# A change to a kernel

A Trainium2 kernel in raw Bass. Each change is traced through the code before it is run; then its result is given, and at the end why.

## The inputs

From the reference program:

~~~python
kernel_name = 'mk_perceiver_d2_seqx_r2_c17fb3'
~~~

The reference program's inputs, by name, type and shape:

~~~text
x: float32 [16, 64, 512]
ctx_1024: float32 [16, 512, 512]
mask_Bx1x1xS2_fk0: float32 [16, 1, 1, 512]
L0_xattn_Wq: float32 [512, 512]
L0_xattn_bq: float32 [512]
L0_xattn_Wk: float32 [512, 512]
L0_xattn_bk: float32 [512]
L0_xattn_Wv: float32 [512, 512]
L0_xattn_bv: float32 [512]
L0_xattn_Wo: float32 [512, 512]
L0_xattn_bo: float32 [512]
L0_attn_key: float32 [4, 512, 512]
L0_attn_value: float32 [4, 512, 512]
L0_attn_time_maa_x: float32 [512]
L0_attn_time_maa_w: float32 [512]
L0_attn_time_maa_k: float32 [512]
L0_attn_time_maa_v: float32 [512]
L0_attn_time_maa_r: float32 [512]
L0_attn_time_maa_w1: float32 [512, 128]
L0_attn_time_maa_w2: float32 [4, 32, 512]
L0_attn_time_decay: float32 [512]
L0_attn_time_decay_w1: float32 [512, 64]
L0_attn_time_decay_w2: float32 [64, 512]
L0_attn_time_faaaa: float32 [8, 64]
L0_attn_W_r: float32 [512, 512]
L0_attn_W_k: float32 [512, 512]
L0_attn_W_v: float32 [512, 512]
L0_attn_W_o: float32 [512, 512]
L0_attn_ln_w: float32 [512]
L0_attn_ln_b: float32 [512]
L0_ffn_w_gate: float32 [1408, 512]
L0_ffn_w_up: float32 [1408, 512]
L0_ffn_w_down: float32 [512, 1408]
L1_attn_q_Wv: float32 [8, 64, 64]
L1_attn_q_Wr: float32 [7, 64, 64]
L1_attn_q_Wl: float32 [7, 64, 64]
L1_attn_q_b: float32 [512]
L1_attn_k_Wv: float32 [8, 64, 64]
L1_attn_k_Wr: float32 [7, 64, 64]
L1_attn_k_Wl: float32 [7, 64, 64]
L1_attn_k_b: float32 [512]
L1_attn_v_Wv: float32 [8, 64, 64]
L1_attn_v_Wr: float32 [7, 64, 64]
L1_attn_v_Wl: float32 [7, 64, 64]
L1_attn_v_b: float32 [512]
L1_attn_o_Wv: float32 [8, 64, 64]
L1_attn_o_Wr: float32 [7, 64, 64]
L1_attn_o_Wl: float32 [7, 64, 64]
L1_attn_o_b: float32 [512]
L1_ffn_w_gate: float32 [2048, 512]
L1_ffn_w_up: float32 [2048, 512]
L1_ffn_w_down: float32 [512, 2048]
~~~

## The kernel

This version passes the check below. Parts that the changes do not touch are left out, as marked.

~~~python
import itertools
import numpy as np
import concourse.bass as bass
from concourse import mybir
F32 = mybir.dt.float32
BF16 = mybir.dt.bfloat16
I32 = mybir.dt.int32
F32R = mybir.dt.float32r
ALU = mybir.AluOpType
ACT = mybir.ActivationFunctionType
AX = mybir.AxisListType
P = 128
B, T, D = 16, 64, 512
KEYS = 512
TOK = B * T
TILES = TOK // P
CH = D // P
HEADS = 16
HD = D // HEADS
PAIRS = HEADS // 2
# ... lines 21 to 34 left out
        self.nc, self.top, self.end, self.at = nc, start, end, {}
    def __call__(self, name, shape, dt, size=4):
        n = int(np.prod(shape[1:])) * size
        at = self.top
        self.top += -(-n // 64) * 64
        assert self.top <= self.end, (name, self.top - self.end)
        self.at[name] = at
# ... lines 42 to 47 left out
    def take(self, name):
        self.taken.append(self.nc.alloc_semaphore(name))
        return self.taken[-1]
# ... lines 51 to 62 left out
        src = d.ins[name]
        src = src.rearrange("(a n) -> a n", a=1) if len(src.shape) == 1 else src.rearrange("h n -> (h n)").rearrange("(a n) -> a n", a=1)
# ... lines 65 to 110 left out
WEIGHT_PIECE = WEIGHT_ROW // 8
STEPS_A_SLOT = 5
# ... lines 113 to 120 left out
    for _ in range(n):
# ... lines 122 to 131 left out
            def _(sp):
                loads(sp)
# ... lines 134 to 156 left out
        def _(act):
            act.wait_ge(var_eps, 1)
            nc.scalar.activation(g.rstd[:, 1, :], g.rstd[:, 0, :], ACT.Sqrt).then_inc(std_done, 1)
            for t in range(TILES):
                if t not in VECTOR_TILES:
                    act.wait_ge(turned, t + 1)
                    to, bank = rows_of(t)
                    nc.scalar.activation(to, bank, ACT.Copy, scale=scale).then_inc(copied, 1)
# ... lines 165 to 185 left out
    summed, done, turned = s("query_summed"), s("query_done"), s("first_turned")
# ... lines 187 to 196 left out
        def _(sp):
            load_constants(sp, g, d, w)
        @block.gpsimd
        def _(pool):
            nc.gpsimd.memset(w.ones[:, :], 1.0).then_inc(w.ones_done, 1)
            for i, (weight, lower) in enumerate(((w.Wk, w.lower_k), (w.Wv, w.lower_v))):
                pool.wait_ge(w.upper_done, i + 1)
                nc.gpsimd.tensor_tensor(lower[:, :, :], weight[:, :, :], w.raw_upper[i], ALU.subtract).then_inc(w.lower_done, 1)
            for c in range(CH):
                pool.wait_ge(w.whole_ready, c + 1)
                nc.gpsimd.dma_start(d.ctxT[0, :, c, :], w.whole[c % 2][:, :]).then_inc(w.whole_stored[c % 2], 16)
# ... lines 208 to 359 left out
def projected_attention(nc, g, d, w):
# ... lines 361 to 367 left out
    ones_done, mean_done, round_step, round_done = w.ones_done, s_("mean_done"), s_("round_step"), s_("round_done")
# ... lines 369 to 376 left out
    score, pv, work = g.bank[0:4], g.bank[4], g.bank[5:8]
# ... lines 378 to 384 left out
    def emptied(what, b, i):
        if what == "out":
            return x_done, 2 * b + i + 1
        if what == "mean":
            return mean_done, 1
        return {"turn": whole_ready, "key": key_ready, "value": value_ready}[what], CH * b + i + 1
    with nc.Block() as block:
# ... lines 392 to 475 left out
            def turn(b, c):
                if b >= B:
                    return
                if c == 0:
                    pe.wait_ge(ctx_loaded[b % 2], 16 * (b // 2 + 1))
                bank, full = bank_for("turn", b, c)
                for kc in range(KC):
                    last = nc.tensor.transpose(bank[:, kc * P:(kc + 1) * P], w.ctx[b % 2][:, kc, c * P:(c + 1) * P], g.ident[:, :])
                last.then_inc(full, 1)
# ... lines 485 to 668 left out
        def _(dve):
# ... lines 670 to 700 left out
            def finish_heads(b):
                dve.wait_ge(sums_ready, b + 1)
                heads = w.headsT[:, :, b % 2 * T:(b % 2 + 1) * T]
                nc.vector.tensor_tensor(heads, pv[:, 0:256].rearrange("p (c n) -> p c n", c=CH), heads,
                                        ALU.mult).then_inc(heads_done, 1)
            def add_out(t, j):
                cols = slice(j * 256, (j + 1) * 256)
                bank, full, count = filled("out", t, j)
                if j == 0:
                    dve.wait_ge(bias_added, t + 1)
                dve.wait_ge(full, count)
                nc.vector.tensor_tensor(g.X[:, t, cols], g.X[:, t, cols], bank[:, 0:256], ALU.add).then_inc(x_done, 1)
            def quantising(b, s):
                it, k0 = b // 2, (b % 2 * 3 + s) * STEPS_A_SLOT
# ... lines 715 to 734 left out
            def rounding(n):
                part = w.abs_piece[:, :]
# ... lines 737 to 752 left out
            def moments(t):
# ... lines 754 to 831 left out
def cross_attention(nc, g, d, w, loads, zeros):
# ... lines 833 to 848 left out
    with nc.Block() as block:
        @block.sync
        def _(sp):
            context_loads(d, w, (2, 3))(sp)
            for b in range(B):
                if b + 3 < B:
                    sp.wait_ge(score_full, 2 * (b + 1))
                    sp.dma_start(w.KT[b % 3][:, :, :], d.ctxT[b + 3]).then_inc(keys_loaded[b % 3], 16)
                if b + 4 < B:
                    sp.wait_ge(half_full, 2 * b + 2)
                    sp.dma_start(w.ctx[b % 4][:, :, :], ctx_dram[b + 4]).then_inc(ctx_loaded[b % 4], 16)
            loads(sp)
        @block.gpsimd
        def _(pool):
            nc.gpsimd.memset(w.zeros[:, :], 0.0).then_inc(zeroed, 1)
            pool.wait_ge(zeroed, 1)
            zeros(pool)
            pool.wait_ge(g.band_zeroed, 2)
            for t in range(TILES):
                pool.wait_ge(heads_done, 2 * t + 2)
                nc.gpsimd.tensor_tensor(g.X[:, t, :], g.X[:, t, :], w.heads[t % 2][:, :], ALU.add).then_inc(x_done, 1)
        @block.tensor
        def _(pe):
            def scores(k):
# ... lines 873 to 877 left out
                for e in range(2):
                    c = 2 * half + e
                    for r in range(4):
                        rows = slice(32 * r, 32 * r + 32)
# ... lines 882 to 951 left out
        def _(act):
# ... lines 953 to 957 left out
            def turned_copy(k, r):
                act.wait_ge(probt_full, 4 * k + r + 1)
                if r == 0 and k > 1:
                    act.wait_ge(half_full, k - 1)
                nc.scalar.activation(turned(k, r)[:, :], probt[(4 * k + r) % 3][:, :], ACT.Copy).then_inc(scalar_copied, 1)
# ... lines 963 to 990 left out
        def _(dve):
# ... lines 992 to 999 left out
            def turned_copy(k, r):
                dve.wait_ge(probt_full, 4 * k + r + 1)
                if k > 1:
                    dve.wait_ge(half_full, k - 1)
                nc.vector.tensor_copy(turned(k, r)[:, :], probt[(4 * k + r) % 3][:, :]).then_inc(vector_copied, 1)
            def finish_heads(b):
# ... lines 1006 to 1014 left out
                for e in range(2):
                    rows = slice(e * T, (e + 1) * T)
# ... lines 1017 to 1021 left out
            def moments(t):
# ... lines 1023 to 1031 left out
            def early_normalise():
# ... lines 1033 to 1035 left out
                for t in range(EARLY_TILES):
                    nc.vector.tensor_scalar(g.XN[:, t, :], g.X[:, t, :], g.mean_var[:, t, 0:1], g.rstd[:, 2, t:t + 1],
                                            ALU.subtract, ALU.mult).then_inc(normed, 1)
# ... lines 1039 to 1051 left out
            nc.vector.tensor_scalar(g.XN[:, final, :], g.X[:, final, :], g.mean_var[:, final, 0:1], g.rstd[:, 2, final:TILES],
                                    ALU.subtract, ALU.mult).then_inc(last_normed, 1)
# ... lines 1054 to 1067 left out
MIX, DECAY_LORA = 32, 64
WHEADS, WHD = 8, 64
WKV_EPS = 0.00064
def time_mix_loads(nc, g, d, w):
    take = lambda name: g.sems.take(f"tmix_{name}_loaded")
    w.masks_loaded, w.lora_loaded, w.mix_loaded, w.decay_loaded = take("masks"), take("lora"), take("mix"), take("decay")
    w.product_loaded = {n: take(n) for n in "kvro"}
    def loads(sp):
# ... lines 1076 to 1078 left out
        sp.dma_start(w.W_k[:, :, :], chunked(d.ins['L0_attn_W_k'])).then_inc(w.product_loaded["k"], 16)
        for i in range(2):
            part = slice(i * DECAY_LORA, (i + 1) * DECAY_LORA)
            sp.dma_start(w.decay_w1[:, :, part], chunked(d.ins['L0_attn_time_decay_w1'])).then_inc(w.decay_loaded, 16)
            sp.dma_start(w.decay_w2[part, :], d.ins['L0_attn_time_decay_w2']).then_inc(w.decay_loaded, 16)
        for n, to in (("v", w.W_v), ("r", w.W_r), ("o", w.W_o)):
            sp.dma_start(to[:, :, :], chunked(d.ins[f'L0_attn_W_{n}'])).then_inc(w.product_loaded[n], 16)
# ... lines 1086 to 1094 stand in the diff
    normed, rows_turned, rows_copied = s("normed"), s("rows_turned"), s("rows_copied")
# ... lines 1096 to 1105 stand in the diff
            loads(sp)
        @block.gpsimd
        def _(pool):
            def add_x(f, j):
                c, tok = place(j)
                pool.wait_ge(mix_scaled[f], j + 1)
                nc.gpsimd.tensor_tensor(w.mixed[f][:, c, tok], w.mixed[f][:, c, tok], g.XNT[:, c, tok],
                                        ALU.add).then_inc(mix_done[f], 1)
            for j in range(8):
                for f in (2, 3):
                    add_x(f, j)
        @block.vector
        def _(dve):
# ... lines 1119 to 1131 left out
            def normalise(t):
                nc.vector.tensor_scalar(g.XN[:, t, :], g.X[:, t, :], g.mean_var[:, t, 0:1], g.rstd[:, 2, t:t + 1],
                                        ALU.subtract, ALU.mult).then_inc(normed, 1)
            def shift(j):
                c, tok = place(j)
# ... lines 1137 to 1139 left out
                nc.vector.tensor_tensor(xx[:, :, 1:T], x[:, :, 0:T - 1], x[:, :, 1:T], ALU.subtract).then_inc(shifted, 1)
                nc.vector.tensor_scalar(xx[:, :, 0], x[:, :, 0], -1.0, None, ALU.mult).then_inc(shifted, 1)
                dve.wait_ge(shifted, 2 * j + 2)
                nc.vector.scalar_tensor_tensor(w.mixed[0][:, c, tok], w.XX[:, c, tok], g.columns[:, c, 2:3],
                                               g.XNT[:, c, tok], ALU.mult, ALU.add).then_inc(lora_in, 1)
            def scale_mix(f, j):
                c, tok = place(j)
                dve.wait_ge(mix_full[f], j + 1)
                nc.vector.scalar_tensor_tensor(w.mixed[f][:, c, tok], bank_of_mix(f, j)[:, :], g.columns[:, c, 3 + f:4 + f],
                                               w.XX[:, c, tok], ALU.add, ALU.mult).then_inc(mix_scaled[f], 1)
            def add_x(f, j):
                c, tok = place(j)
# ... lines 1152 to 1157 stand in the diff
            for t in range(4, 6):
                normalise(t)
            for j in range(4):
                shift(j)
            normalise(6)
            last_rstd()
            normalise(TILES - 1)
# ... lines 1165 to 1172 left out
                add_x(0, j)
                shift(4 + j)
            dve.wait_ge(lora_full, 2)
            for j in range(4, 8):
                for f in (2, 3, 0, 1):
# ... lines 1178 to 1188 stand in the diff
            def turn_rows(t):
                pe.wait_ge(normed, t + 1)
                for c in range(CH):
                    last = nc.tensor.transpose(g.bank[t][:, c * P:(c + 1) * P], g.XN[:, t, c * P:(c + 1) * P], g.ident[:, :])
                last.then_inc(rows_turned, 1)
            def lora(half):
                for kc in range(CH):
                    pe.wait_ge(lora_in, CH * half + kc + 1)
                    last = nc.tensor.matmul(lora_bank[:, :], w.maa_w1[:, kc, :],
                                            w.mixed[0][:, kc, half * 512:(half + 1) * 512],
                                            start=kc == 0, stop=kc == CH - 1)
                last.then_inc(lora_full, 1)
            def mix(f, j):
                c, tok = place(j)
                if j > 0 and not (f == 1 and j < CH):
                    pe.wait_ge(mix_scaled[f], j)
                rows = slice(f * MIX, (f + 1) * MIX)
                nc.tensor.matmul(bank_of_mix(f, j)[:, :], w.maa_w2[rows, c * P:(c + 1) * P], w.loraT[rows, tok],
                                 start=True, stop=True).then_inc(mix_full[f], 1)
            def turned_out(name, f, weight, j):
                c, tok = place(j)
                pe.wait_ge(mix_done[f], 4 * (j // CH) + 4)
                product(f"{name}{j}", [(weight[:, kc, c * P:(c + 1) * P], w.mixed[f][:, kc, tok]) for kc in range(CH)])
            def value(t):
                pe.wait_ge(mix_done[2], 4 * (t // 4) + 4)
                product(f"v{t}", [(w.mixed[2][:, kc, t * P:(t + 1) * P], w.W_v[:, kc, :]) for kc in range(CH)])
            def low_decay(half):
                tok = slice(half * 512, (half + 1) * 512)
# ... lines 1217 to 1227 stand in the diff
            keep_running(nc, g, g.bank[7], 2)
            pe.wait_ge(w.lora_loaded, 16)
            pe.wait_ge(rows_copied, 1)
            lora(0)
            turn_rows(6)
# ... lines 1233 to 1239 left out
            for f in (0, 2, 3):
                pe.wait_ge(mix_scaled[1], f + 1)
                mix(f, 0)
            pe.wait_ge(w.product_loaded["k"], 16)
# ... lines 1244 to 1252 left out
            pe.wait_ge(mix_scaled[0], 4)
# ... lines 1254 to 1256 left out
            pe.wait_ge(w.product_loaded["v"], 16)
            for j in range(4, 6):
                for f in (2, 3, 0, 1):
                    mix(f, j)
                value(j - 4)
            for j in range(6, 8):
                for f in (2, 3, 0, 1):
                    mix(f, j)
                value(j - 4)
            pe.wait_ge(w.product_loaded["r"], 16)
# ... lines 1267 to 1279 stand in the diff
                act.wait_ge(proj_full, USE[name] + 1)
                return bank_of(name)[:, :]
# ... lines 1282 to 1296 stand in the diff
            def receptance(j):
                c, tok = place(j)
                bank = ready(f"r{j}")
                nc.scalar.activation(w.XX[:, c, tok], bank, ACT.Copy, scale=g.columns[:, c, 8:9]).then_inc(bonus, 1)
                nc.scalar.activation(w.rT[:, c, tok], bank, ACT.Copy).then_inc(proj_done, 1)
# ... lines 1302 to 1304 left out
            def copy_rows(t):
                act.wait_ge(rows_turned, t + 1)
                nc.scalar.activation(g.XNT[:, :, t * P:(t + 1) * P], g.bank[t][:, :].rearrange("p (c n) -> p c n", c=CH),
                                     ACT.Copy).then_inc(rows_copied, 1)
# ... lines 1309 to 1314 left out
            lora_tanh(0)
            copy_rows(6)
            copy_rows(7)
            for j in range(4):
                key(j)
# ... lines 1320 to 1329 stand in the diff
                receptance(j)
            low_decay(1)
# ... lines 1332 to 1339 stand in the diff
                receptance(j)
# ... lines 1341 to 1386 stand in the diff
                        last = nc.tensor.matmul(g.bank[t][rows, h * WHD:(h + 1) * WHD], w.AT[rows, t, h * T:(h + 1) * T],
                                                g.XN[rows, t, h * WHD:(h + 1) * WHD], start=True, stop=True)
                last.then_inc(y_full, 1)
            def turn(t):
                pe.wait_ge(normed, t + 1)
                for c in range(CH):
                    last = nc.tensor.transpose(g.bank[t][:, c * P:(c + 1) * P], w.y[:, t, c * P:(c + 1) * P], g.ident[:, :])
                last.then_inc(turned, 1)
            def out_product(t):
                pe.wait_ge(turned_copied, CH * (t + 1))
                for kc in range(CH):
# ... lines 1398 to 1416 stand in the diff
            def turned_copy(t):
                act.wait_ge(turned, t + 1)
# ... lines 1419 to 1469 stand in the diff
                dve.wait_ge(var_done, t + 1)
                nc.vector.tensor_scalar(w.moments[:, 0, t, :], w.moments[:, 0, t, :], 1.0 / WHD, WKV_EPS, ALU.mult,
                                        ALU.add).then_inc(var_eps, 1)
            def normalise(t):
# ... lines 1474 to 1499 stand in the diff
        for i in range(3):
            flat = d.fp4[i].rearrange("p n -> (p n)").rearrange("(r n) -> r n", n=INTER0 if i == 2 else D)
            sp.dma_start(w.raw[i][:, :, :], flat.rearrange("(r p) n -> p r n", p=P)).then_inc(g.fp4_loaded[i], 16)
    return loads
# ... lines 1504 to 1514 left out
def fp4_layer(nc, g, w, loads):
    s = lambda n: g.sems.take(f"ffn0_{n}")
# ... lines 1517 to 1526 left out
    gate, up, work = g.bank[0:3], g.bank[3:6], g.bank[6:8]
# ... lines 1528 to 1535 left out
        i, r, at, n = FP4_PIECES[j]
# ... lines 1537 to 1541 left out
    with nc.Block() as block:
        @block.sync
        def _(sp):
            sp.wait_ge(weight_turned, len(FP4_PIECES))
            loads(sp)
        @block.gpsimd
        def _(pool):
            pool.wait_ge(normed, TILES)
            with pool.Fori(1, TILES) as t:
                pool.wait_ge(xq_full, t)
                nc.gpsimd.tensor_copy(w.xq[:, :], g.XN[:, t, :]).then_inc(xq_ready, 1)
# ... lines 1553 to 1631 left out
        def _(act):
# ... lines 1633 to 1662 left out
            def root(k):
                lo, hi = GROUPS[k]
                act.wait_ge(var_eps, k + 1)
                nc.scalar.activation(g.rstd[:, 1, lo:hi], g.rstd[:, 0, lo:hi], ACT.Sqrt).then_inc(std_done, 1)
# ... lines 1667 to 1677 left out
        def _(dve):
            quantise = Quantiser(nc, w.qtmp)
            def normalise(k):
# ... lines 1681 to 1694 left out
            def tokens(t, first):
                src = g.XN[:, 0, :] if first else w.xq[:, :]
# ... lines 1697 to 1785 left out
def sparse_stage(nc, g, w, loads):
# ... lines 1787 to 1800 left out
    spread = lambda ap: ap.unsqueeze(2).to_broadcast([P, PAIRS, T])
    prob = lambda v: w.prob[v % len(w.prob)]
    STEPS_MORE = 8
    with nc.Block() as block:
        @block.sync
        def _(sp):
            loads(sp)
# ... lines 1808 to 1827 left out
        def _(pe):
# ... lines 1829 to 1847 left out
            def scores(group):
# ... lines 1849 to 1852 left out
                for half in range(2):
                    for b in range(4):
                        at, tok = b * P + half * T, slice((4 * group + b) * T, (4 * group + b + 1) * T)
                        for e in range(2):
                            for r in range(4):
                                rows = slice(32 * r, 32 * r + 32)
# ... lines 1859 to 1861 left out
            def turn(v):
                pe.wait_ge(scaled, v + 1)
                if v == 0:
                    pe.wait_ge(taken, 16 + TILES)
                else:
                    pe.wait_ge(probt_ready, v)
                for b in range(4):
                    last = nc.tensor.transpose(probt[:, b * P:(b + 1) * P], prob(v)[:, b * P:(b + 1) * P], g.ident[:, :])
                last.then_inc(probt_full, 1)
            def products(v):
# ... lines 1872 to 1875 left out
                for e in range(2):
                    for b in range(4):
                        for half in range(2):
                            rows = slice(half * T, (half + 1) * T)
# ... lines 1880 to 1883 left out
            def out_product(t):
# ... lines 1885 to 1888 left out
                tok = slice(t % 2 * P, (t % 2 + 1) * P)
# ... lines 1890 to 1894 left out
            def values(t):
# ... lines 1896 to 1958 left out
        def _(dve):
            def add_out(t):
                dve.wait_ge(out_full, t + 1)
                dve.wait_ge(bias_added, t + 1)
                nc.vector.tensor_tensor(g.X[:, t, :], g.X[:, t, :], out[:, :], ALU.add).then_inc(x_done, 1)
                if t > 0:
                    dve.wait_ge(x_done, t)
                    nc.vector.bn_stats(g.stats[:, t - 1, :], g.X[:, t - 1, :]).then_inc(moments_done, 1)
# ... lines 1967 to 1979 left out
            def value_rows(t):
                dve.wait_ge(full, 2 * 2 + t + 1)
                for e in range(2):
                    rows = slice(e * T, (e + 1) * T)
                    for half in range(2):
                        cols = slice(half * 256, (half + 1) * 256)
                        ins = nc.vector.tensor_tensor(w.VB[half * T:(half + 1) * T, 2 * t + e, :], value_bank(t)[rows, cols],
# ... lines 1987 to 2037 left out
def ternary_layer(nc, g, w, out):
# ... lines 2039 to 2048 left out
    gate, up, work, out_bank, x_bank = g.bank[0:2], g.bank[2:4], g.bank[4:6], g.bank[6], g.bank[7]
# ... lines 2050 to 2053 left out
    def weight_copy(k):
        i, j = k // PIECES, k % PIECES
        src = weight_bank(k)
# ... lines 2057 to 2065 left out
    with nc.Block() as block:
        @block.sync
        def _(sp):
            rows = out.rearrange("b t d -> (b t) d").rearrange("(n p) d -> p n d", p=P)
            for t in range(TILES):
                sp.wait_ge(x_done, t + 1)
                sp.dma_start(rows[:, t, :], g.X[:, t, :]).then_inc(g.out_stored, 16)
            sp.wait_ge(g.out_stored, 16 * TILES)
# ... lines 2074 to 2086 left out
        def _(pe):
# ... lines 2088 to 2134 left out
            def out_product(t):
# ... lines 2136 to 2213 left out
        def _(dve):
            def moments():
# ... lines 2216 to 2272 left out
            def add_out(t):
                dve.wait_ge(out_full, t + 1)
                dve.wait_ge(worth_done, t + 1)
                if t > 0:
                    dve.wait_ge(x_done, t)
                nc.vector.tensor_scalar(w.y[:, :], out_bank[:, :], w.out_worth[:, t % 2:t % 2 + 1], None, ALU.mult).then_inc(x_scaled, 1)
                dve.wait_ge(x_scaled, t + 1)
                nc.vector.tensor_tensor(g.X[:, t, :], g.X[:, t, :], w.y[:, :], ALU.add).then_inc(x_done, 1)
# ... lines 2281 to 2300 left out
def build(nc, ins, out):
    d = Group()
    d.ins, d.ident, d.wkv_masks, d.diagonal, d.sparse = (ins, ins["ident"], ins["wkv_masks"], ins["diagonal"],
                                                         ins["sparse"])
# ... lines 2305 to 2307 left out
    d.mask = nc.dram_tensor("mask_scratch", (B, KEYS), F32, kind="Internal").ap()
# ... lines 2309 to 2318 left out
    g.X = a("X", [P, TILES, D], F32)
    g.XN = a("XN", [P, TILES, D], F32)
    g.XNT = a("XNT", [P, CH, TOK], F32)
    g.ident = a("ident", [P, P], F32)
    g.ident16 = a("ident16", [P, P], BF16, 2)
    g.rows = a("rows", [P, len(ROWS), D], F32)
    g.columns = a("columns", [P, CH, 16], F32)
    g.abs_sum, g.mean, g.inv_mean = (a(n, [P, 4], F32) for n in ("abs_sum", "mean", "inv_mean"))
# ... lines 2327 to 2329 left out
    g.bank = [nc.alloc_psum_tensor(f"bank{i}", [P, 512], F32) for i in range(8)]
# ... lines 2331 to 2333 left out
    g.ident_loaded, g.loaded, g.rows_loaded = (g.sems.take(n) for n in ("ident_loaded", "columns_loaded", "rows_loaded"))
# ... lines 2335 to 2339 left out
    def projected_attention_buffers():
        w = Group()
        take = lambda name, n: [g.sems.take(f"l0x_{name}{i}") for i in range(n)]
# ... lines 2343 to 2348 left out
        w.spread = a("l0x_spread", [P, PAIRS * HD], F32)
# ... lines 2350 to 2354 left out
        w.mask = [a(f"l0x_mask{i}", [P, KEYS], F32) for i in range(2)]
# ... lines 2356 to 2364 left out
        part, size = [P, CH, KEYS], CH * KEYS * 4
# ... lines 2366 to 2373 left out
        w.query_weights_loaded, w.mask_rows_loaded, w.mask_ready, w.abs_loaded = (
            g.sems.take(n) for n in ("query_weights_loaded", "mask_rows_loaded", "mask_ready", "abs_loaded"))
        return w
    def attention_buffers():
# ... lines 2378 to 2395 left out
        w.heads = [a(f"l1x_heads{i}", [P, D], F32) for i in range(2)]
        w.zeros = a("l1x_zeros", [P, KEYS], F32)
        assert a.top <= head
        w.ctx_loaded, w.keys_loaded = g.ctx_loaded, g.keys_loaded
        return w
    def time_mix_buffers():
        w = Group()
# ... lines 2403 to 2417 stand in the diff
        w = Group()
        wide, size = [P, IC0, D], IC0 * D * 4
        w.raw = [a.over("f0_raw0", wide, F32, "tm_mixed0", 2 * CH * TOK * 4 - size), a.over("f0_raw1", wide, F32, "tm_kT"),
                 a.over("f0_raw2", [P, CH, INTER0], F32, "tm_Wk")]
        w.gateT, w.upT = (a.over(f"f0_{n}", [P, CH, INTER0], F32, below) for n, below in (("gateT", "tm_XX"), ("upT", "tm_mixed2")))
        w.downT = a.over("f0_downT", wide, F32, "tm_mixed0", 2 * CH * TOK * 4 - size)
        w.silu, w.h, w.hq, w.hT = (a.over(f"f0_{n}", [P, INTER0], F32, "tm_kT", i * INTER0 * 4)
                                   for i, n in enumerate(("silu", "h", "hq", "hT")))
        at = lambda name, shape, k: a.over(name, shape, F32, "XNT", k * D * 4)
# ... lines 2427 to 2438 left out
        w.QT, w.kT = (a(f"sp_{n}", [P, CH, TOK], F32) for n in ("QT", "kT"))
# ... lines 2440 to 2508 left out
def kernel(**inputs):
# ... lines 2510 to 2512 left out
    arrays, ins = {}, {}
    for name, a in inputs.items():
        a = np.ascontiguousarray(a)
        arrays[f"in_{name}"] = a
        ins[name] = nc.dram_tensor(f"in_{name}", a.shape, mybir.dt.from_np(a.dtype), kind="ExternalInput").ap()
    for name, a in shape_constants().items():
        arrays[f"const_{name}"] = a
        ins[name] = nc.dram_tensor(f"const_{name}", a.shape, mybir.dt.from_np(a.dtype), kind="ExternalInput").ap()
# ... lines 2521 to 2524 left out
~~~

## The check

Each version is built for the chip and then run in the instruction-level simulator with its race detector on. The run must end, and the outputs must be finite and agree with the reference within bounds. A version can fail by a data race, a semaphore race, a deadlock, NaN or inf, wrong values, a read of memory that it has not written, or a refusal by the build. The simulator fills memory that was never written with NaN and refuses most reads of bytes that still belong to an earlier tile.

## Change 1, to the kernel above

~~~diff
--- before.py
+++ after.py
@@ -1086,9 +1086,51 @@
         sp.dma_start(w.wkv_masks[:, :, :], d.wkv_masks.rearrange("p (m t) -> p m t", m=7)).then_inc(w.masks_loaded, 16)
         sp.dma_start(w.diagonal[:, :], d.diagonal).then_inc(w.masks_loaded, 16)
     return loads
-USE = {name: n for n, name in enumerate(
-    ["k0", "k1", "k2", "k3", "low0", "w0", "w1", "w2", "w3", "v0", "v1", "v2", "v3", "r0", "r1", "r2", "r3", "low1",
-     "k4", "k5", "k6", "k7", "w4", "w5", "w6", "w7", "v4", "v5", "v6", "v7", "r4", "r5", "r6", "r7"])}
+LEVELS = 7
+HALF = TOK // 2
+DECAYS_AT = {level: HALF - (HALF >> (level - 2)) for level in range(2, LEVELS - 1)}
+def level_products(nc, w, bank, level, m):
+    r = w.XX if level == 0 else w.rT
+    for i in range(2):
+        for h in range(WHEADS):
+            rows = slice(h % 2 * WHD, (h % 2 + 1) * WHD)
+            at = (4 * i + h // 2) * T
+            for e in range(2):
+                tok = slice((2 * m + i) * P + e * T, (2 * m + i) * P + (e + 1) * T)
+                last = nc.tensor.matmul(bank[2 * m + h % 2][e * T:(e + 1) * T, at:at + T],
+                                        w.kT[rows, h // 2, tok], r[rows, h // 2, tok], start=True, stop=True)
+    return last
+def take_level(nc, w, bank, level, j):
+    flat_AT = w.AT.rearrange("p t n -> p (t n)")
+    at = flat_AT[:, j // 2 * 2 * D:(j // 2 * 2 + 2) * D].rearrange("p (k e t) -> p k e t", e=2, t=T)[:, :, j % 2, :]
+    src = bank[j][:, :].rearrange("p (k t) -> p k t", t=T)
+    if level == 0:
+        mask = w.diagonal[:, :].unsqueeze(1).to_broadcast([P, WHEADS, T])
+        return nc.vector.tensor_tensor(at, src, mask, ALU.mult)
+    h = 1 << (level - 1)
+    odd = lambda ap: ap.rearrange("p k (g e t) -> p k g e t", e=2, t=h)[:, :, :, 1, :]
+    mask = w.wkv_masks[:, level, :].rearrange("p (g e t) -> p g e t", e=2, t=h)[:, :, 1, :]
+    mask = mask.unsqueeze(1).to_broadcast([P, WHEADS, T // (2 * h), h])
+    return nc.vector.copy_predicated(odd(at), mask, odd(src))
+def block_decays(w, level, q):
+    n = HALF >> (level - 1)
+    at = q * HALF + DECAYS_AT[level] if level > 1 else q * HALF
+    return (w.decays if level > 1 else w.WT)[:, :, at:at + n]
+def update_operands(nc, w, level, q):
+    h = 1 << (level - 1)
+    n = HALF // h
+    pair = block_decays(w, level, q).rearrange("p c (g e) -> p c g e", e=2)
+    for x, side in ((w.rT, 1), (w.kT, 0)):
+        part = x[:, :, q * HALF:(q + 1) * HALF].rearrange("p c (g e t) -> p c g e t", e=2, t=h)[:, :, :, side, :]
+        ins = nc.vector.tensor_tensor(
+            part, part, pair[:, :, :, 1 - side].unsqueeze(3).to_broadcast([P, CH, n // 2, h]), ALU.mult)
+    return ins
+def halve_decays(nc, w, level, q):
+    pair = block_decays(w, level, q).rearrange("p c (g e) -> p c g e", e=2)
+    return nc.vector.tensor_tensor(block_decays(w, level + 1, q), pair[:, :, :, 0], pair[:, :, :, 1], ALU.mult)
+ORDER = ["k0", "k1", "k2", "k3", "low0", "w0", "w1", "w2", "w3", "v0", "v1", "v2", "v3", "r0", "r1", "r2", "r3", "low1",
+     "k4", "k5", "k6", "k7", "w4", "w5", "w6", "w7", "v4", "v5", "r4", "v6", "r5", "v7", "r6", "r7"]
+USE = {name: n for n, name in enumerate(ORDER)}
 def time_mix(nc, g, w, loads):
     s = lambda n: g.sems.take(f"tmix_{n}")
     stats_done, aggr_done, var_eps, std_done, rstd_done = s("ln_stats"), s("ln_aggr"), s("ln_var_eps"), s("ln_std"), s("ln_rstd")
@@ -1096,10 +1138,17 @@
     shifted, lora_in, lora_full, lora_done = s("shifted"), s("lora_in"), s("lora_full"), s("lora_done")
     mix_full, mix_scaled, mix_done = ([s(f"{n}{f}") for f in range(4)] for n in ("mix_full", "mix_scaled", "mix_done"))
     proj_full, proj_done, bonus, decay_done = s("proj_full"), s("proj_done"), s("bonus"), s("decay_done")
+    value_summed, value_mean, values_done = s("value_summed"), s("value_mean"), s("values_done")
+    level_full, level_taken, updated, halved = s("level_full"), s("level_taken"), s("updated"), s("halved")
+    heads = lambda ap: ap.rearrange("p (h n) -> p h n", n=WHD)
     mix_bank, bank_of = g.bank[0:4], lambda name: g.bank[4 + USE[name] % 4]
     bank_of_mix = lambda f, j: mix_bank[j] if f == 1 and j < CH else mix_bank[f]
     lora_bank = mix_bank[0]
     place = lambda j: (j % CH, slice(j // CH * 512, (j // CH + 1) * 512))
+    def emptied(name):
+        n = USE[name] + 1
+        values = sum(x[0] == "v" for x in ORDER[:n])
+        return (values_done, values) if name[0] == "v" else (proj_done, n - values)
     with nc.Block() as block:
         @block.sync
         def _(sp):
@@ -1152,6 +1201,30 @@
                 dve.wait_ge(mix_scaled[f], j + 1)
                 nc.vector.tensor_tensor(w.mixed[f][:, c, tok], w.mixed[f][:, c, tok], g.XNT[:, c, tok],
                                         ALU.add).then_inc(mix_done[f], 1)
+            def value(t):
+                name = f"v{t}"
+                dve.wait_ge(proj_full, USE[name] + 1)
+                bank = bank_of(name)
+                nc.vector.tensor_reduce(w.moments[:, 0, t, :], heads(bank[:, :]), AX.X, ALU.add).then_inc(value_summed, 1)
+                dve.wait_ge(value_summed, t + 1)
+                nc.vector.tensor_scalar(w.moments[:, 1, t, :], w.moments[:, 0, t, :], 1.0 / WHD, None,
+                                        ALU.mult).then_inc(value_mean, 1)
+                dve.wait_ge(value_mean, t + 1)
+                nc.vector.tensor_tensor(heads(g.XN[:, t, :]), heads(bank[:, :]),
+                                        w.moments[:, 1, t, :].unsqueeze(2).to_broadcast([P, WHEADS, WHD]),
+                                        ALU.subtract).then_inc(values_done, 1)
+            def take(level, j):
+                dve.wait_ge(level_full, 2 * level + j // 2 + 1)
+                take_level(nc, w, g.bank, level, j).then_inc(level_taken, 1)
+            def update(level):
+                if level == 1:
+                    dve.wait_ge(decay_done, CH)
+                    dve.wait_ge(proj_full, USE["v3"] + 1)
+                else:
+                    dve.wait_ge(halved, level - 1)
+                update_operands(nc, w, level, 0).then_inc(updated, 1)
+                if level < LEVELS - 2:
+                    halve_decays(nc, w, level, 0).then_inc(halved, 1)
             for t in range(4):
                 normalise(t)
             last_moments()
@@ -1178,11 +1251,22 @@
                     scale_mix(f, j)
                 add_x(0, j)
                 add_x(1, j)
+                value(j - 4)
+            for f in range(4):
+                dve.wait_ge(mix_done[f], 8)
+            dve.wait_ge(w.masks_loaded, 16 * 2)
+            for level in range(LEVELS):
+                for j in range(4):
+                    take(level, j)
+                if 1 <= level < LEVELS - 1:
+                    update(level)
+                if level >= LEVELS - 4:
+                    value(4 + level - (LEVELS - 4))
         @block.tensor
         def _(pe):
             def product(name, pairs):
                 if USE[name] >= 4:
-                    pe.wait_ge(proj_done, USE[name] - 3)
+                    pe.wait_ge(*emptied(ORDER[USE[name] - 4]))
                 for i, (lhsT, rhs) in enumerate(pairs):
                     last = nc.tensor.matmul(bank_of(name)[:, :], lhsT, rhs, start=i == 0, stop=i == len(pairs) - 1)
                 last.then_inc(proj_full, 1)
@@ -1217,11 +1301,22 @@
                 pe.wait_ge(mix_done[0], 4 * half + 4)
                 product(f"low{half}", [(w.decay_w1[:, kc, :], w.mixed[0][:, kc, tok]) for kc in range(CH)])
             def decay(half):
-                pe.wait_ge(proj_done, USE[f"low{half}"] + 1)
+                pe.wait_ge(*emptied(f"low{half}"))
                 for c in range(CH):
                     rows = slice(c % 2 * DECAY_LORA, (c % 2 + 1) * DECAY_LORA)
                     product(f"w{4 * half + c}", [(w.decay_w2[rows, c * P:(c + 1) * P],
                                                   w.decayT[rows, half * 512:(half + 1) * 512])])
+            def products_of(level):
+                if level == 0:
+                    pe.wait_ge(*emptied("r3"))
+                    for f in range(4):
+                        pe.wait_ge(mix_scaled[f], 8)
+                if level >= 2:
+                    pe.wait_ge(updated, level - 1)
+                for m in range(2):
+                    if level >= 1:
+                        pe.wait_ge(level_taken, 4 * (level - 1) + 2 * m + 2)
+                    level_products(nc, w, g.bank, level, m).then_inc(level_full, 1)
             keep_running(nc, g, g.bank[7], 1)
             for t in range(6):
                 turn_rows(t)
@@ -1267,13 +1362,26 @@
             for j in range(4):
                 turned_out("r", 3, w.W_r, j)
             low_decay(1)
-            for j in range(4, 8):
-                turned_out("k", 1, w.W_k, j)
+            turned_out("k", 1, w.W_k, 4)
+            products_of(0)
+            turned_out("k", 1, w.W_k, 5)
+            products_of(1)
+            turned_out("k", 1, w.W_k, 6)
+            turned_out("k", 1, w.W_k, 7)
+            products_of(2)
             decay(1)
-            for t in range(4, 8):
-                value(t)
-            for j in range(4, 8):
-                turned_out("r", 3, w.W_r, j)
+            value(4)
+            products_of(3)
+            value(5)
+            turned_out("r", 3, w.W_r, 4)
+            products_of(4)
+            value(6)
+            turned_out("r", 3, w.W_r, 5)
+            products_of(5)
+            value(7)
+            turned_out("r", 3, w.W_r, 6)
+            products_of(6)
+            turned_out("r", 3, w.W_r, 7)
         @block.scalar
         def _(act):
             def ready(name):
@@ -1282,15 +1390,13 @@
             def key(j):
                 c, tok = place(j)
                 nc.scalar.activation(w.kT[:, c, tok], ready(f"k{j}"), ACT.Copy).then_inc(proj_done, 1)
-            def value(t):
-                nc.scalar.activation(g.XN[:, t, :], ready(f"v{t}"), ACT.Copy).then_inc(proj_done, 1)
             def low_decay(half):
                 nc.scalar.activation(w.decayT[:, half * 512:(half + 1) * 512], ready(f"low{half}"), ACT.Tanh).then_inc(proj_done, 1)
             def decay(half):
                 for j in range(4 * half, 4 * half + 4):
                     c, tok = place(j)
                     nc.scalar.activation(w.WT[:, c, tok], ready(f"w{j}"), ACT.Exp, bias=g.columns[:, c, 7:8]).then_inc(proj_done, 1)
-                act.wait_ge(proj_done, USE[f"w{4 * half + 3}"] + 1)
+                act.wait_ge(*emptied(f"w{4 * half + 3}"))
                 for j in range(4 * half, 4 * half + 4):
                     c, tok = place(j)
                     nc.scalar.activation(w.WT[:, c, tok], w.WT[:, c, tok], ACT.Exp, scale=-1.0).then_inc(decay_done, 1)
@@ -1320,10 +1426,6 @@
             low_decay(0)
             lora_tanh(1)
             decay(0)
-            value(0)
-            value(1)
-            value(2)
-            value(3)
             for f in range(4):
                 act.wait_ge(mix_scaled[f], 4)
             for j in range(4):
@@ -1332,8 +1434,6 @@
             for j in range(4, 8):
                 key(j)
             decay(1)
-            for t in range(4, 8):
-                value(t)
             for f in range(4):
                 act.wait_ge(mix_scaled[f], 8)
             for j in range(4, 8):
@@ -1341,46 +1441,28 @@
 def wkv(nc, g, w, loads):
     s = lambda n: g.sems.take(f"wkv_{n}")
     level_full, level_taken, updated, halved = s("level_full"), s("level_taken"), s("updated"), s("halved")
-    y_full = s("y_full")
-    summed, mean_done, centred, squared, var_done = s("summed"), s("mean"), s("centred"), s("squared"), s("var")
+    y_full, squared, var_done = s("y_full"), s("squared"), s("var")
     var_eps, std_done, rstd_done, normed = s("var_eps"), s("std"), s("rstd"), s("normed")
     turned, turned_copied, out_full, x_done = s("turned"), s("turned_copied"), s("out_full"), s("x_done")
     heads = lambda ap: ap.rearrange("p (h n) -> p h n", n=WHD)
     spread = lambda ap: ap.unsqueeze(2).to_broadcast([P, WHEADS, WHD])
-    LEVELS = 7
-    HALF = TOK // 2
-    decays = [None, w.WT] + [w.decay_pair[level % 2] for level in range(2, LEVELS - 1)]
     with nc.Block() as block:
         @block.sync
         def _(sp):
-            sp.wait_ge(level_full, TILES // 2 * LEVELS)
+            sp.wait_ge(level_full, 2 * LEVELS)
             loads(sp)
-        @block.gpsimd
-        def _(pool):
-            for t in range(TILES):
-                pool.wait_ge(centred, t + 1)
-                nc.gpsimd.tensor_tensor(w.AT[:, t, :], w.y[:, t, :], w.y[:, t, :], ALU.mult).then_inc(squared, 1)
         @block.tensor
         def _(pe):
-            def level_products(level, q):
-                r = w.XX if level == 0 else w.rT
+            def products_of(level):
                 if level >= 2:
-                    pe.wait_ge(updated, 2 * (level - 2) + q + 1)
-                for m in (2 * q, 2 * q + 1):
+                    pe.wait_ge(updated, level - 1)
+                for m in range(2, 4):
                     if level >= 1:
-                        pe.wait_ge(level_taken, TILES * (level - 1) + 2 * m + 2)
-                    for i in range(2):
-                        for h in range(WHEADS):
-                            rows = slice(h % 2 * WHD, (h % 2 + 1) * WHD)
-                            at = (4 * i + h // 2) * T
-                            for e in range(2):
-                                tok = slice((2 * m + i) * P + e * T, (2 * m + i) * P + (e + 1) * T)
-                                last = nc.tensor.matmul(g.bank[2 * m + h % 2][e * T:(e + 1) * T, at:at + T],
-                                                        w.kT[rows, h // 2, tok], r[rows, h // 2, tok],
-                                                        start=True, stop=True)
-                    last.then_inc(level_full, 1)
+                        pe.wait_ge(level_taken, 4 * (level - 1) + 2 * (m - 2) + 2)
+                    level_products(nc, w, g.bank, level, m).then_inc(level_full, 1)
             def outputs(t):
-                pe.wait_ge(level_taken, TILES * (LEVELS - 1) + t // 2 * 2 + 2)
+                if t >= TILES // 2:
+                    pe.wait_ge(level_taken, 4 * (LEVELS - 1) + (t - 4) // 2 * 2 + 2)
                 for h in range(WHEADS):
                     for e in range(2):
                         rows = slice(e * T, (e + 1) * T)
@@ -1398,19 +1480,38 @@
                     last = nc.tensor.matmul(g.bank[t][:, :], w.XX[:, kc, t * P:(t + 1) * P], w.W_o[:, kc, :],
                                             start=kc == 0, stop=kc == CH - 1)
                 last.then_inc(out_full, 1)
-            for level in range(LEVELS):
-                for q in range(2):
-                    level_products(level, q)
-            for t in range(TILES):
-                outputs(t)
+            products_of(0)
+            outputs(0)
+            outputs(1)
+            products_of(1)
+            outputs(2)
+            outputs(3)
             pe.wait_ge(w.product_loaded["o"], 16)
             turn(0)
-            for t in range(TILES):
+            products_of(2)
+            turn(1)
+            out_product(0)
+            products_of(3)
+            turn(2)
+            out_product(1)
+            products_of(4)
+            turn(3)
+            out_product(2)
+            products_of(5)
+            out_product(3)
+            products_of(6)
+            for t in range(4, TILES):
+                outputs(t)
+            turn(4)
+            for t in range(4, TILES):
                 if t + 1 < TILES:
                     turn(t + 1)
                 out_product(t)
         @block.scalar
         def _(act):
+            def square(t):
+                act.wait_ge(y_full, t + 1)
+                nc.scalar.activation(w.AT[:, t, :], g.bank[t][:, :], ACT.Square).then_inc(squared, 1)
             def root(t):
                 act.wait_ge(var_eps, t + 1)
                 nc.scalar.activation(w.moments[:, 1, t, :], w.moments[:, 0, t, :], ACT.Sqrt).then_inc(std_done, 1)
@@ -1419,51 +1520,36 @@
                 for c in range(CH):
                     nc.scalar.activation(w.XX[:, c, t * P:(t + 1) * P], g.bank[t][:, c * P:(c + 1) * P], ACT.Identity,
                                          scale=g.columns[:, c, 9:10], bias=g.columns[:, c, 10:11]).then_inc(turned_copied, 1)
-            for t in range(1, TILES + 2):
-                if t <= TILES:
+            square(0)
+            square(1)
+            root(0)
+            square(2)
+            square(3)
+            root(1)
+            turned_copy(0)
+            root(2)
+            turned_copy(1)
+            root(3)
+            turned_copy(2)
+            turned_copy(3)
+            for t in range(4, TILES + 2):
+                if t < TILES:
+                    square(t)
+                if 4 <= t - 1 < TILES:
                     root(t - 1)
-                if t >= 2:
+                if 4 <= t - 2:
                     turned_copy(t - 2)
         @block.vector
         def _(dve):
-            flat_AT = w.AT.rearrange("p t n -> p (t n)")
             def take(level, j):
-                dve.wait_ge(level_full, TILES // 2 * level + j // 2 + 1)
-                at = flat_AT[:, j // 2 * 2 * D:(j // 2 * 2 + 2) * D].rearrange(
-                    "p (k e t) -> p k e t", e=2, t=T)[:, :, j % 2, :]
-                src = g.bank[j][:, :].rearrange("p (k t) -> p k t", t=T)
-                if level == 0:
-                    mask = w.diagonal[:, :].unsqueeze(1).to_broadcast([P, WHEADS, T])
-                    nc.vector.tensor_tensor(at, src, mask, ALU.mult).then_inc(level_taken, 1)
-                else:
-                    h = 1 << (level - 1)
-                    odd = lambda ap: ap.rearrange("p k (g e t) -> p k g e t", e=2, t=h)[:, :, :, 1, :]
-                    mask = w.wkv_masks[:, level, :].rearrange("p (g e t) -> p g e t", e=2, t=h)[:, :, 1, :]
-                    mask = mask.unsqueeze(1).to_broadcast([P, WHEADS, T // (2 * h), h])
-                    nc.vector.copy_predicated(odd(at), mask, odd(src)).then_inc(level_taken, 1)
-            def update(level, q):
-                h = 1 << (level - 1)
-                n = HALF // h
-                pair = decays[level][:, :, q * n:(q + 1) * n].rearrange("p c (g e) -> p c g e", e=2)
+                dve.wait_ge(level_full, 2 * level + (j - 4) // 2 + 1)
+                take_level(nc, w, g.bank, level, j).then_inc(level_taken, 1)
+            def update(level):
                 if level > 1:
-                    dve.wait_ge(halved, 2 * (level - 2) + q + 1)
-                for x, side in ((w.rT, 1), (w.kT, 0)):
-                    part = x[:, :, q * HALF:(q + 1) * HALF].rearrange("p c (g e t) -> p c g e t", e=2, t=h)[:, :, :, side, :]
-                    ins = nc.vector.tensor_tensor(
-                        part, part, pair[:, :, :, 1 - side].unsqueeze(3).to_broadcast([P, CH, n // 2, h]), ALU.mult)
-                ins.then_inc(updated, 1)
+                    dve.wait_ge(halved, level - 1)
+                update_operands(nc, w, level, 1).then_inc(updated, 1)
                 if level < LEVELS - 2:
-                    nc.vector.tensor_tensor(decays[level + 1][:, :, q * (n // 2):(q + 1) * (n // 2)], pair[:, :, :, 0],
-                                            pair[:, :, :, 1], ALU.mult).then_inc(halved, 1)
-            def centre(t):
-                dve.wait_ge(y_full, t + 1)
-                nc.vector.tensor_reduce(w.moments[:, 0, t, :], heads(g.bank[t][:, :]), AX.X, ALU.add).then_inc(summed, 1)
-                dve.wait_ge(summed, t + 1)
-                nc.vector.tensor_scalar(w.moments[:, 1, t, :], w.moments[:, 0, t, :], 1.0 / WHD, None,
-                                        ALU.mult).then_inc(mean_done, 1)
-                dve.wait_ge(mean_done, t + 1)
-                nc.vector.tensor_tensor(heads(w.y[:, t, :]), heads(g.bank[t][:, :]), spread(w.moments[:, 1, t, :]),
-                                        ALU.subtract).then_inc(centred, 1)
+                    halve_decays(nc, w, level, 1).then_inc(halved, 1)
             def variance(t):
                 dve.wait_ge(squared, t + 1)
                 nc.vector.tensor_reduce(w.moments[:, 0, t, :], heads(w.AT[:, t, :]), AX.X, ALU.add).then_inc(var_done, 1)
@@ -1474,26 +1560,29 @@
                 dve.wait_ge(std_done, t + 1)
                 nc.vector.reciprocal(w.moments[:, 0, t, :], w.moments[:, 1, t, :]).then_inc(rstd_done, 1)
                 dve.wait_ge(rstd_done, t + 1)
-                nc.vector.tensor_tensor(heads(w.y[:, t, :]), heads(w.y[:, t, :]), spread(w.moments[:, 0, t, :]),
+                nc.vector.tensor_tensor(heads(w.y[:, t, :]), heads(g.bank[t][:, :]), spread(w.moments[:, 0, t, :]),
                                         ALU.mult).then_inc(normed, 1)
             def add_out(t):
                 dve.wait_ge(out_full, t + 1)
                 nc.vector.tensor_tensor(g.X[:, t, :], g.X[:, t, :], g.bank[t][:, :], ALU.add).then_inc(x_done, 1)
-            dve.wait_ge(w.masks_loaded, 16 * 2)
+            behind = {1: [(variance, 0), (variance, 1)], 2: [(normalise, 0), (variance, 2), (normalise, 1)],
+                      3: [(variance, 3), (normalise, 2)], 4: [(normalise, 3), (add_out, 0)], 5: [(add_out, 1)],
+                      6: [(add_out, 2)]}
             for level in range(LEVELS):
-                for q in range(2):
-                    for j in range(4 * q, 4 * q + 4):
-                        take(level, j)
-                    if 1 <= level < LEVELS - 1:
-                        update(level, q)
-            for t in range(TILES + 5):
-                if 2 <= t < TILES + 2:
+                for j in range(4, 8):
+                    take(level, j)
+                if 1 <= level < LEVELS - 1:
+                    update(level)
+                for work, t in behind.get(level, []):
+                    work(t)
+            for t in range(4, TILES + 5):
+                if 4 <= t - 1 < TILES:
+                    variance(t - 1)
+                if 4 <= t - 2 < TILES:
                     normalise(t - 2)
-                if t < TILES:
-                    centre(t)
-                if 1 <= t <= TILES:
-                    variance(t - 1)
-                if t >= 5:
+                if t == 5:
+                    add_out(3)
+                if t >= 9:
                     add_out(t - 5)
 def fp4_loads(g, d, w):
     def loads(sp):
@@ -2403,15 +2492,14 @@
         w.XX = a("tm_XX", [P, CH, TOK], F32)
         w.mixed = [a(f"tm_mixed{i}", [P, CH, TOK], F32) for i in range(4)]
         w.WT, w.rT = w.mixed[0], w.mixed[1]
-        w.AT, w.y = (w.mixed[i][:, :, :].rearrange("p c n -> p (c n)").rearrange("p (t n) -> p t n", n=D) for i in (2, 3))
+        w.AT, w.y = (x[:, :, :].rearrange("p c n -> p (c n)").rearrange("p (t n) -> p t n", n=D) for x in (g.XNT, w.mixed[3]))
         w.kT = a("tm_kT", [P, CH, TOK], F32)
         w.loraT, w.decayT = (a(f"tm_{n}", [P, TOK], F32) for n in ("loraT", "decayT"))
         w.wkv_masks, w.diagonal = a("tm_wkv_masks", [P, 7, T], I32), a("tm_diagonal", [P, T], F32)
         w.W_k, w.W_v, w.W_r, w.W_o = (a(f"tm_W{n}", [P, CH, D], F32) for n in "kvro")
         w.maa_w1, w.decay_w1 = (a(f"tm_{n}", [P, CH, P], F32) for n in ("maa_w1", "decay_w1"))
         w.maa_w2, w.decay_w2 = (a(f"tm_{n}", [P, D], F32) for n in ("maa_w2", "decay_w2"))
-        w.decay_pair = [w.W_k[:, :, :].rearrange("p c n -> p (c n)").rearrange("p (c n) -> p c n", c=CH),
-                        w.W_v[:, :, :].rearrange("p c n -> p (c n)").rearrange("p (c n) -> p c n", c=CH)]
+        w.decays = w.mixed[2]
         w.moments = a("tm_moments", [P, 2, TILES, WHEADS], F32)
         return w
     def fp4_buffers():
~~~

### Trace

1. Hunks in order.
 - Module helpers: `level_products`, `take_level`, `block_decays`, `update_operands`, `halve_decays`. `ORDER` now interleaves v4..v7 with r4..r7.
 - `time_mix` head: semaphores `value_summed`, `value_mean`, `values_done`, `level_full`, `level_taken`, `updated`, `halved`; function `emptied`.
 - Vector engine of `time_mix`: `value`, `take`, `update`, and levels 0..6 for tokens 0..511.
 - Tensor engine of `time_mix`: `product` and `decay` wait through `emptied`; `products_of` on banks 0..3; new issue order.
 - Scalar engine of `time_mix`: `value` removed, wait constants through `emptied`.
 - `wkv`: GpSimd block removed; the tensor engine does m = 2, 3 with `outputs`, `turn`, `out_product` in between; the scalar engine squares; the vector engine has the table `behind`.
 - Buffers: `w.AT` moves to `g.XNT`, `w.decays = w.mixed[2]`, `decay_pair` is dropped.

2. Product order against `ORDER`. The tensor engine issues k0..3, low0, w0..3 (partly in left-out lines), v0..3, r0..3, low1, k4, k5, k6, k7, w4..7, v4, v5, r4, v6, r5, v7, r6, r7. The printed part equals `ORDER`. `proj_done` is now raised by the scalar engine alone, in the order k0..3, low0, w0..3, r0..3, low1, k4..7, w4..7, r4..7. `emptied("r3")` gives 17 - 4 = 13, and 4+1+4+4 = 13. `emptied("w7")` gives 26 - 4 = 22, and 13+1+4+4 = 22. The counts hold.

3. Does bank reuse in `time_mix` block on itself? r0 (index 13) waits for v0, `values_done` >= 1. The vector engine runs `value(0)` at the end of trip j = 4, which needs only v0, issued right after the four mixes of j = 4. For the later ones, r5 (index 30) waits for v4, so `values_done` >= 5. `value(4)` follows level 3's takes, and `products_of(3)` stands before r5. v7 waits for v5, behind level 4, and `products_of(4)` comes before v7. r7 waits for v6, behind level 5, and `products_of(5)` comes before r7. No cycle here.

4. Banks 0..3 are also the mix banks. `products_of(0)` waits `mix_scaled[f] >= 8` for all f, so the vector engine has read every mix bank. At later levels m = 0 waits `level_taken >= 4*(level-1)+2` and m = 1 two more, which are exactly the takes of banks 2m and 2m+1. This closes on the line `pe.wait_ge(level_taken, 4 * (level - 1) + 2 * m + 2)`.

5. `AT` over `XNT`: do readers of `XNT` remain at the first take? `add_x` on both engines and the mixes read it; the vector engine waits `mix_done[f] >= 8` for each f first. It closes there. The flat index of a take is block (4i + h//2)*2 + h%2 = 8i + h, so row t = 2m+i, head h, as `outputs` reads it.

6. `decays` over `mixed[2]`, q = 0: level 2 occupies 0:256, level 3 256:384, level 4 384:448, level 5 448:480. All lie in columns 0..511. v0..v3 read those columns, and `update(1)` waits `proj_full >= USE["v3"] + 1`. v4..v7 read columns from 512 up, which do not overlap. `update(1)` waits `decay_done >= 4`, the first half's second exponentials. This closes.

7. `value` on the vector engine: reduce, wait, scale, wait, subtract. The Trainium skill (VectorE: DVE Perf Modes) warns that a same-engine read of a fresh write needs a semaphore; both reads of `moments` have one. The subtract takes one PSUM input, which the PSUM page permits. Centring v before the product replaces centring y, because the product is linear over tokens.

8. `wkv`, first trips. The tensor engine runs `products_of(0)` (`level_full` = 2), `outputs(0)`, `outputs(1)` (`y_full` = 2), `products_of(1)` (`level_full` = 4 after `level_taken` 2 and 4), `outputs(2)`, `outputs(3)`, then the wait for W_o, then `turn(0)`. The body of `turn` starts with `pe.wait_ge(normed, t + 1)`, hence `normed >= 1`. Only after it comes `products_of(2)`.

9. Who raises `normed`? In `wkv` it is raised only by `normalise(t)`, with `.then_inc(normed, 1)`, on the vector engine. Where does `normalise(0)` stand? The table says `behind = {1: [(variance, 0), (variance, 1)], 2: [(normalise, 0), (variance, 2), (normalise, 1)], ...}`. The loop runs `take(level, j)` for j = 4..7, then `update(level)`, and only then the entries of `behind`. So `normalise(0)` follows all four takes of level 2.

10. The vector engine by hand. Level 0 takes are satisfied with `level_full` 1 and 2. Level 1 takes are satisfied with 3 and 4; then come `update(1)`, `variance(0)` and `variance(1)`, fed by `square(0)` and `square(1)`. At level 2, `take(2, 4)` waits `level_full >= 2*2 + 0 + 1 = 5`. The value is 4 until `products_of(2)` runs. The tensor engine waits at `turn(0)` for `normed >= 1`, and the vector engine waits at `take(2, 4)` before `normalise(0)`. Each waits for the other.

11. Can anything else break the ring? The scalar engine raises `var`-side values only: `root(0)` completes after `variance(0)`, then `square(2)`, `square(3)` run and `root(1)` completes. `turned_copy(0)` then waits `turned >= 1` from `turn(0)`. It increments neither `level_full` nor `normed`. The sync engine waits `level_full >= 14`. The vector and tensor streams are separate, and each engine's waits stand in its own program order, so no later instruction passes the blocked wait. The Trainium skill's TensorE page allows only a pull-ahead of weight loads, while matmuls stay in program order, so `products_of(2)` cannot produce its increment early.

12. Are the other turns placed alike? `turn(1)` precedes `products_of(3)`, with `normalise(1)` behind level 2: satisfiable. `turn(2)` precedes `products_of(4)`, behind level 3: satisfiable. `turn(3)` precedes `products_of(5)`, behind level 4: satisfiable. Only `turn(0)` is one level too early against its `normalise(0)`.

13. Remaining places. `square(t)` overwrites `AT[:, t, :]` after `y_full`, raised by the last matmul that reads it. Loads into the old `mixed` 0/1 and `kT` wait for `level_full` 14, after every product of `wkv`. No other fault appears in the printed lines, and the SBUF allocations stay equal.

14. Weighing: `time_mix` traces through, and no ordering fault precedes the ring in steps 8 to 11. That ring holds on every schedule because it rests on fixed program order and exact counts (`level_full` 4 against 5, `normed` 0 against 1). The forecast is a deadlock in `wkv`, at `turn(0)` against `take(2, 4)`.

Verdict before the run: it deadlocks (chance of passing: 3 in 100).

### Result

The version deadlocked.

~~~text
DeadlockException: Deadlock detected!
simulate(): machine quiescent with 37 timeline(s) still parked — deadlock:
  core 0 I-9028: parked on SemWait { wait: SyncWait { sync_type: semaphore, id: 160, ant_name: Some("wkv_level_full"), wait_mode: sem_ge_imm, wait_value: Some(14), wait_reg: None }, receive_overhead_ns: 0 }
  core 0 I-9229: parked on SemWait { wait: SyncWait { sync_type: semaphore, id: 170, ant_name: Some("wkv_normed"), wait_mode: sem_ge_imm, wait_value: Some(1), wait_reg: None }, receive_overhead_ns: 29 }
  core 0 I-9726: parked on SemWait { wait: SyncWait { sync_type: semaphore, id: 171, ant_name: Some("wkv_turned"), wait_mode: sem_ge_imm, wait_value: Some(1), wait_reg: None }, receive_overhead_ns: 8 }
[cut]
~~~

## Trying a fix

Steps 8 to 10 found it: I-9229 is `turn(0)` on `wkv_normed` 1; I-9726 is `turned_copy(0)`, I-9028 the sync wait for 14. The cut hides `take(2, 4)`. The repair must issue `products_of(2)` before `turn(0)`; step 12 clears the other turns.

~~~diff
--- before.py
+++ after.py
@@ -1488,6 +1488,6 @@
             outputs(3)
             pe.wait_ge(w.product_loaded["o"], 16)
+            products_of(2)
             turn(0)
-            products_of(2)
             turn(1)
             out_product(0)
~~~

`products_of(2)` needs only `updated` 1 and the level 1 takes, so `level_full` reaches 6 and `normalise(0)` and `normalise(1)` follow. `root(1)` precedes `turned_copy(0)`, so `turn(1)` and `out_product(0)` proceed; later levels and tiles 4 to 7 trace through likewise. No count or buffer changes, and bank 0 is still rewritten only after `normed`. The remaining risk is a race or wrong value after the stopping point that the deadlock hid. Chance of passing: 88 in 100.

The patched version passed the check.

The run confirms that the swap of two calls ends the deadlock, and that the outputs agree with no race reported; the patched version was not run on a chip. The patch cures the fault. "The repair must issue `products_of(2)` before `turn(0)`" is too strong: by the code, `(normalise, 0)` at the end of `behind[1]` would also open the ring (not run).

## Why change 1 failed

The rule comes from the code: each engine meets its waits in program order, so no producer may stand behind a wait that needs its own result. Before the change the tensor engine issued every level product before the first `outputs` and `turn`, and the vector engine took every level before `normalise`, so no turn stood ahead of a level. A chip would hang as well: the Trainium skill's page on debugging hangs lists an unsatisfiable set of semaphore waits as a cause.

The trace in hindsight. Steps 8 to 10 decided it. The printed part of the first run's message shows `turn(0)` parked on `normed` 1; the vector engine's wait at `take(2, 4)` is not in that part, but follows from the printed code, and the patched run agrees with it.

Step 5 is false in "the mixes read it": `mix` reads `w.maa_w2` and `w.loraT`, and `scale_mix` reads a bank, `g.columns` and `w.XX`; `add_x` and `shift` read `XNT`. Step 11 is false in "`var`-side values only": the scalar engine raises `squared`, `std_done` and `turned_copied`. Step 13 is false in "after every product of `wkv`": `level_full` 14 follows the last level product, while `outputs(4)` and `out_product(4)` come later. None of these touches the ring.

Step 2 rested partly on left-out lines for the order.

To carry over. When work is interleaved on engines that wait for each other, write their issue orders side by side and check that no wait's producer sits, directly or through other engines, behind a wait for something the waiting engine issues later.
